# A change to a kernel

A Trainium2 kernel in raw Bass. Each change is traced through the code before it is run; then its result is given, and at the end why.

## The inputs

From the reference program:

~~~python
kernel_name = 'mk_vit_tower_d1_tok_img1024_r4_8afc2c'
~~~

The reference program's inputs, by name, type and shape:

~~~text
x: float32 [64, 3, 96, 96]
L0_tok_ln1_w: float32 [768]
L0_tok_ln1_b: float32 [768]
L0_tok_lin_w: float32 [768, 256]
L0_tok_lin_b: float32 [256]
L0_tok_ln2_w: float32 [256]
L0_tok_ln2_b: float32 [256]
L0_tok_pos_embedding: float32 [1, 37, 256]
L0_tok_cls_token: float32 [1, 1, 256]
L0_attn_Wq: float32 [256, 256]
L0_attn_bq: float32 [256]
L0_attn_Wk: float32 [256, 256]
L0_attn_bk: float32 [256]
L0_attn_Wv: float32 [256, 256]
L0_attn_bv: float32 [256]
L0_attn_Wo: float32 [256, 256]
L0_attn_bo: float32 [256]
L0_ffn_Wg: float32 [256, 1024]
L0_ffn_bg: float32 [1024]
L0_ffn_Wu: float32 [256, 1024]
L0_ffn_bu: float32 [1024]
L0_ffn_Wd: float32 [1024, 256]
L0_ffn_bd: float32 [256]
L0_ffn_Wq: float32 [256, 512]
L0_ffn_keys: float32 [4, 64, 2, 64]
L0_ffn_down_embed: float32 [1024, 256]
L0_ffn_up_embed: float32 [1024, 256]
~~~

## The kernel

This version passes the check below. Parts that the changes do not touch are left out, as marked.

~~~python
from contextlib import ExitStack
import concourse.bass as bass
from concourse import mybir
F32 = mybir.dt.float32
BF16 = mybir.dt.bfloat16
ALU = mybir.AluOpType
ACT = mybir.ActivationFunctionType
AX = mybir.AxisListType.X
B, CH, IMG, P = 64, 3, 96, 16
NP_ = (IMG // P) ** 2
S = NP_ + 1
PD = P * P * CH
D = 256
H, DK = 16, 16
G = 3
R = G * S
C = R + 1
NA = -(-B // G)
KP = PD // 128
KD = D // 128
HC = H // KD
HB = H // 4
N = B * S
NB = -(-N // 128)
F = 1024
KF = F // 128
PH, NK, RET = 4, 64, 64
NE = 1024
XR = NE // NK
T8 = 8
EPS = 1e-5
BIG = 65536.0
def late(t, n):
    return not isinstance(t, int) or t >= n
def steps(engine, body, n, ahead, behind):
    first = -ahead
    lo = 4
    hi = n - ahead
    hi -= (hi - lo) % 2
    for t in range(first, lo):
        body(t // 2, t % 2, lambda k, t=t: 0 <= t + k < n)
    with engine.Fori(lo // 2, hi // 2) as j:
        for u in (0, 1):
            body(j, u, lambda k: True)
    for t in range(hi, n + behind):
        body(t // 2, t % 2, lambda k, t=t: 0 <= t + k < n)
def tile_at(j, u, k):
    q = u + k
    return 2 * j + q, j + q // 2, q % 2
def vit_tower(nc, I, out, h1_dram):
    with ExitStack() as ctx:
        def sb(name, shape, dt=F32):
            return ctx.enter_context(nc.sbuf_tensor(name, shape, dt))
        def sem(name):
            return ctx.enter_context(nc.semaphore(name))
        ident = sb("ident", [128, 128])
        nident = sb("nident", [C, C])
        headmask = sb("headmask", [128, HC])
# ... lines 59 to 66 left out
        wq = sb("wq", [128, KD, D])
        wk = sb("wk", [128, KD, D])
        wv = sb("wv", [128, KD, D])
        wo = sb("wo", [128, KD, D])
        bq = sb("bq", [128, KD])
        bk = sb("bk", [128, KD])
# ... lines 73 to 75 left out
        mask_b = sb("mask_b", [4, 2 * C + 2 * HB * C], BF16)
        sum_lhs = sb("sum_lhs", [C + 4, C], BF16)
# ... lines 78 to 98 left out
        rep_ready = sem("rep_ready")
# ... lines 100 to 105 left out
        with ExitStack() as ca:
            def sa(name, shape, dt=F32):
                return ca.enter_context(nc.sbuf_tensor(name, shape, dt))
            def pa(name, shape):
                return ca.enter_context(nc.psum_tensor(name, shape, F32))
# ... lines 111 to 128 left out
            qT = sa("qT", [128, KD, C])
            kT = sa("kT", [128, KD, C])
            qTb = sa("qTb", [128, KD, C], BF16)
            q_exp = sa("q_exp", [128, KD, HC, C])
            k_exp = sa("k_exp", [128, KD, HC, C], BF16)
            v_aug = sa("v_aug", [C, 2, H, DK + 1])
            mx = sa("mx", [C, H])
# ... lines 136 to 146 left out
            x_loaded = [ctx.enter_context(nc.semaphore(f"x_loaded{u}")) for u in (0, 1)]
            st1_ready = sem("st1_ready")
            mv1_ready = sem("mv1_ready")
            st2_ready = sem("st2_ready")
            mv2_ready = sem("mv2_ready")
            st3_ready = sem("st3_ready")
            mv3_ready = sem("mv3_ready")
            ve_ready = [ctx.enter_context(nc.semaphore(f"ve_ready{k}")) for k in range(3)]
# ... lines 155 to 161 left out
            y_ready = sem("y_ready")
# ... lines 163 to 166 left out
            hn_ready = sem("hn_ready")
            hnT_ps = sem("hnT_ps")
            hnT_ready = sem("hnT_ready")
            qk_ps = sem("qk_ps")
            v_ps = sem("v_ps")
            qk_ready = sem("qk_ready")
            qb_ready = sem("qb_ready")
            kexp_ready = sem("kexp_ready")
            qexp_ready = sem("qexp_ready")
            v_ready = sem("v_ready")
            s_ps = sem("s_ps")
            max_ready = sem("max_ready")
            diag_ready = sem("diag_ready")
            st_ps = sem("st_ps")
# ... lines 181 to 215 left out
            def _(sp):
                def load_x(t, j, u):
                    if late(t, 2):
                        sp.wait_ge(xn_ready, t - 1)
                    sp.dma_start(xin[:, u, :], I["x"][t, :, :]).then_inc(x_loaded[u], 16)
# ... lines 221 to 228 left out
                def body(j, u, has):
                    if has(4):
                        load_x(*tile_at(j, u, 4))
                    if has(-1):
                        store(*tile_at(j, u, -1))
# ... lines 234 to 239 left out
                for r in range(H // HB):
                    sp.dma_start(diag[C:C + 4, r * HB:(r + 1) * HB, :],
                                 mask_b[:, 2 * C + HB * C:2 * C + 2 * HB * C]
                                 .rearrange("p (a b) -> p a b", a=HB)).then_inc(mask_moved, 16)
                sp.wait_ge(const_c, 1)
                sp.dma_start(sum_lhs[C:C + 4, :], mask_b[:, C:2 * C]).then_inc(mask_moved, 16)
                steps(sp, body, NA, 4, 1)
                for u in (0, 1):
                    sp.wait_ge(h1_stored[u], 16 * ((NA + 1 - u) // 2))
            @block.gpsimd
            def _(pool):
                pool.memset(ln2_w[:, :], 0.0).then_inc(pos_zero, 1)
                pool.memset(pos_add[:, :], 0.0).then_inc(pos_zero, 1)
                pool.memset(pos[:, :], 0.0).then_inc(pos_zero, 1)
                pool.memset(sum_lhs[:, :], 1.0).then_inc(const_c, 1)
                pool.memset(eps[:, :], EPS).then_inc(const_f, 1)
                pool.memset(mhalf[:, :], -0.5).then_inc(const_f, 1)
                pool.wait_ge(const_f, 2)
                pool.wait_ge(w_a, n_loads_a)
                def make_rstd(k, t, var, dst):
                    pool.tensor_tensor(ve[:, k, :], var, eps[0:C, :], ALU.add).then_inc(ve_ready[k], 1)
                    pool.wait_ge(ve_ready[k], t + 1)
                    return pool.tensor_tensor(dst, ve[:, k, :], mhalf[0:C, :], ALU.pow)
                def body(j, u, has):
                    if has(1):
                        t, _, u1 = tile_at(j, u, 1)
                        pool.wait_ge(mv2_ready, t + 1)
                        make_rstd(1, t, mv2[:, u1, 1:2], rstd[:, 1, u1:u1 + 1]).then_inc(rstd2_ready, 1)
                    if has(3):
                        t, _, u3 = tile_at(j, u, 3)
                        pool.wait_ge(mv1_ready, t + 1)
                        make_rstd(0, t, mv1[:, u3, 1:2], rstd[:, 0, u3:u3 + 1]).then_inc(rstd1_ready, 1)
                    if has(1):
                        t, _, u1 = tile_at(j, u, 1)
                        pool.wait_ge(mv3_ready, t + 1)
                        make_rstd(2, t, mv3[:, u1, 1:2], rstd[:, 2, u1:u1 + 1]).then_inc(rstd3_ready, 1)
                    if has(0):
                        t = tile_at(j, u, 0)[0]
                        pool.wait_ge(max_ready, t + 1)
                        pool.tensor_tensor(diag[0:C, :, :],
                                           nident[:, :].unsqueeze(1).to_broadcast([C, H, C]),
                                           mx[:, :].unsqueeze(2).to_broadcast([C, H, C]),
                                           ALU.mult).then_inc(diag_ready, 1)
                    if has(1):
                        t, _, u1 = tile_at(j, u, 1)
                        pool.wait_ge(h_ready, t + 1)
                        if late(t, 2):
                            pool.wait_ge(h1_ready, t - 1)
                        pool.tensor_tensor(hb[:, u1, :], h[:, u1, :], bo[:, :], ALU.add).then_inc(hb_ready, 1)
                steps(pool, body, NA, 3, 1)
            @block.vector
            def _(dve):
                dve.wait_ge(w_a, n_loads_a)
                dve.tensor_copy(mask_b[:, :], mask_f[:, :]).then_inc(mask_ready, 1)
                dve.tensor_copy(ln1_b_rep[:, :, :],
                                ln1_b[:, :].unsqueeze(2).to_broadcast([128, KP, C])).then_inc(rep_ready, 1)
                dve.memset(v_aug[:, :, :, :], 1.0).then_inc(rep_ready, 1)
                dve.wait_ge(bias_ps, 1)
                dve.tensor_tensor(lin_bias[:, :], ps_l[0:C, 0:D], lin_bias[:, :], ALU.add).then_inc(rep_ready, 1)
                dve.tensor_tensor(lin_w[:, :, :], lin_w[:, :, :],
                                  ln1_w[:, :].unsqueeze(2).to_broadcast([128, KP, D]),
                                  ALU.mult).then_inc(fold_ready, 1)
                dve.wait_ge(w_b, n_loads_rows)
                dve.tensor_tensor(pos_add[:, :], pos_add[:, :], pos[:, :], ALU.add).then_inc(pos_ready, 1)
                dve.wait_ge(pos_ready, 1)
                dve.wait_ge(rep_ready, 3)
                def normalise(t, j, u):
                    dve.wait_ge(pv_ps, t + 1)
                    pv = ps_o[0:C, 0:H * (DK + 1)].rearrange("p (h d) -> p h d", h=H)
                    dve.reciprocal(rden[:, :], pv[:, :, DK]).then_inc(rden_ready, 1)
                    dve.wait_ge(rden_ready, t + 1)
                    dve.tensor_tensor(o[:, :].rearrange("p (h d) -> p h d", h=H), pv[:, :, 0:DK],
                                      rden[:, :].unsqueeze(2).to_broadcast([C, H, DK]),
                                      ALU.mult).then_inc(o_ready, 1)
                def row_max(t, j, u):
                    dve.wait_ge(s_ps, t + 1)
                    dve.tensor_reduce(mx[:, :], ps_s[0:C, :, 0:HB * C].rearrange("p b (h k) -> p b h k", h=HB),
                                      AX, ALU.max).then_inc(max_ready, 1)
                def residual(t, j, u):
                    dve.wait_ge(wo_ps, t + 1)
                    dve.wait_ge(hb_ready, t + 1)
                    if late(t, 2):
                        dve.wait_ge(h1_stored[u], 16 * j)
                    dve.tensor_tensor(h1[:, u, :], ps_o[0:C, 0:D], hb[:, u, :], ALU.add).then_inc(h1_ready, 1)
                def stats1(t, j, u):
                    dve.wait_ge(x_loaded[u], 16 * (j + 1))
                    dve.bn_stats(st1[:, u, 0:6], xin[:, u, 0:PD // 2])
                    if late(t, 3):
                        dve.wait_ge(st2_ready, t - 1)
                    dve.bn_stats(st1[:, u, 6:12], xin[:, u, PD // 2:PD]).then_inc(st1_ready, 1)
                def aggregate(ready, mv, st, done, t, u):
                    if isinstance(t, int):
                        dve.wait_ge(ready, t + 1)
                    dve.bn_aggr(mv[:, u, :], st[:, u, :]).then_inc(done, 1)
                def norm1(t, j, u):
                    dve.wait_ge(rstd1_ready, t + 1)
                    if late(t, 2):
                        dve.wait_ge(xT_ps, t - 1)
                        dve.wait_ge(st3_ready, t - 1)
                    dve.tensor_scalar(xn[:, u, :], xin[:, u, :], mv1[:, u, 0:1], rstd[:, 0, u:u + 1],
                                      ALU.subtract, ALU.mult).then_inc(xn_ready, 1)
                def embed(t, j, u):
                    dve.wait_ge(lin_ps, t + 1)
                    dve.tensor_tensor(y[:, :], ps_l[0:C, 0:D], lin_bias[:, :], ALU.add).then_inc(y_ready, 1)
                    dve.wait_ge(y_ready, t + 1)
                    dve.bn_stats(st2[:, u, :], y[:, :]).then_inc(st2_ready, 1)
                def layer_norm2(t, j, u):
                    if not isinstance(t, int):
                        dve.wait_ge(st1_ready, t + 3)
                    dve.wait_ge(rstd2_ready, t + 1)
                    dve.tensor_scalar(yn[:, :], y[:, :], mv2[:, u, 0:1], rstd[:, 1, u:u + 1],
                                      ALU.subtract, ALU.mult).then_inc(yn_ready, 1)
                def tokens(t, j, u):
                    dve.wait_ge(yn_ready, t + 1)
                    dve.tensor_tensor(yw[:, :], yn[:, :], ln2_w[:, :], ALU.mult).then_inc(yw_ready, 1)
                    dve.wait_ge(yw_ready, t + 1)
                    dve.tensor_tensor(h[:, u, :], yw[:, :], pos_add[:, :], ALU.add).then_inc(h_ready, 1)
                    dve.wait_ge(h_ready, t + 1)
                    dve.bn_stats(st3[:, u, :], h[:, u, :]).then_inc(st3_ready, 1)
                def norm3(t, j, u):
                    dve.wait_ge(rstd3_ready, t + 1)
                    dve.tensor_scalar(hn[:, :], h[:, u, :], mv3[:, u, 0:1], rstd[:, 2, u:u + 1],
                                      ALU.subtract, ALU.mult).then_inc(hn_ready, 1)
                def expand(t, j, u):
                    mask = headmask[:, :].unsqueeze(2).to_broadcast([128, HC, C])
                    dve.wait_ge(v_ps, t + 1)
                    dve.tensor_tensor(v_aug[:, u, :, 0:DK], ps_l[0:C, 0:D].rearrange("p (h d) -> p h d", h=H),
                                      bv[:, :].rearrange("p (h d) -> p h d", h=H), ALU.add).then_inc(v_ready, 1)
                    dve.wait_ge(qk_ready, t + 1)
                    for c in range(KD):
                        i = dve.tensor_tensor(k_exp[:, c, :, :], kT[:, c, :].unsqueeze(1).to_broadcast([128, HC, C]),
                                              mask, ALU.mult)
                    i.then_inc(kexp_ready, 1)
                    for c in range(KD):
                        i = dve.tensor_tensor(q_exp[:, c, :, :], qT[:, c, :].unsqueeze(1).to_broadcast([128, HC, C]),
                                              mask, ALU.mult)
                    i.then_inc(qexp_ready, 1)
                def body(j, u, has):
                    t1, u1 = tile_at(j, u, 1)[::2]
                    t3, u3 = tile_at(j, u, 3)[::2]
                    if has(1):
                        embed(*tile_at(j, u, 1))
                    if has(3):
                        stats1(*tile_at(j, u, 3))
                    if has(1):
                        aggregate(st2_ready, mv2, st2, mv2_ready, t1, u1)
                    if has(-1):
                        normalise(*tile_at(j, u, -1))
                    if has(1):
                        layer_norm2(*tile_at(j, u, 1))
                    if has(3):
                        aggregate(st1_ready, mv1, st1, mv1_ready, t3, u3)
                    if has(1):
                        tokens(*tile_at(j, u, 1))
                    if has(3):
                        norm1(*tile_at(j, u, 3))
                    if has(1):
                        aggregate(st3_ready, mv3, st3, mv3_ready, t1, u1)
                    if has(0):
                        row_max(*tile_at(j, u, 0))
                    if has(1):
                        norm3(*tile_at(j, u, 1))
                    if has(-1):
                        residual(*tile_at(j, u, -1))
                    if has(1):
                        expand(*tile_at(j, u, 1))
                steps(dve, body, NA, 3, 1)
            @block.scalar
            def _(act):
                def copy_xT(t, j, u):
                    act.wait_ge(xT_ps, t + 1)
                    if late(t, 1):
                        act.wait_ge(lin_ps, t)
                    act.activation(xT[:, 0:4, :], ps_x[:, 0:4 * C].rearrange("p (k c) -> p k c", k=4), ACT.Copy)
                    act.activation(xT[:, 4:KP, :], ps_y[:, 0:2 * C].rearrange("p (k c) -> p k c", k=2),
                                   ACT.Copy).then_inc(xT_ready, 1)
                def copy_oT(t, j, u):
                    act.wait_ge(oT_ps, t + 1)
                    act.activation(oT[:, :, :], ps_o[:, 0:KD * C].rearrange("p (k c) -> p k c", k=KD),
                                   ACT.Copy).then_inc(oT_ready, 1)
                def copy_hnT(t, j, u):
                    act.wait_ge(hnT_ps, t + 1)
                    act.activation(hnT[:, :, :], ps_y[:, 0:KD * C].rearrange("p (k c) -> p k c", k=KD),
                                   ACT.Copy).then_inc(hnT_ready, 1)
                def exp_scores(t, j, u):
                    act.wait_ge(st_ps, t + 1)
                    for b in range(4):
                        i = act.activation(pT[:, b * HB:(b + 1) * HB, :],
                                           ps_s[0:C, b, 0:HB * C].rearrange("p (h q) -> p h q", h=HB),
                                           ACT.Exp, scale=float(DK) ** -0.5)
                    i.then_inc(p_ready, 1)
                def copy_qk(t, j, u):
                    act.wait_ge(qk_ps, t + 1)
                    if late(t, 1):
                        act.wait_ge(qexp_ready, t)
                    for c in range(KD):
                        act.activation(kT[:, c, :], ps_x[:, (KD + c) * C:(KD + c + 1) * C], ACT.Identity,
                                       bias=bk[:, c:c + 1])
                    for c in range(KD):
                        i = act.activation(qT[:, c, :], ps_x[:, c * C:(c + 1) * C], ACT.Identity,
                                           bias=bq[:, c:c + 1])
                    i.then_inc(qk_ready, 1)
                    act.wait_ge(qk_ready, t + 1)
                    act.activation(qTb[:, :, :], qT[:, :, :], ACT.Copy).then_inc(qb_ready, 1)
                def body(j, u, has):
                    if has(-1):
                        copy_oT(*tile_at(j, u, -1))
                    if has(2):
                        copy_xT(*tile_at(j, u, 2))
                    if has(1):
                        copy_hnT(*tile_at(j, u, 1))
                    if has(0):
                        exp_scores(*tile_at(j, u, 0))
                    if has(1):
                        copy_qk(*tile_at(j, u, 1))
# ... lines 455 to 460 left out
            def _(pe):
                pe.wait_ge(w_a, n_loads_a)
                pe.wait_ge(rep_ready, 1)
                for k in range(KP):
                    i = pe.matmul(ps_l[0:C, 0:D], ln1_b_rep[:, k, :], lin_w[:, k, :], start=k == 0, stop=k == KP - 1)
                i.then_inc(bias_ps, 1)
                pe.wait_ge(mask_moved, 16 * (H // HB + 1))
                def transpose_x(t, j, u):
                    pe.wait_ge(xn_ready, t + 1)
# ... lines 470 to 475 left out
                def transpose_o(t, j, u):
                    pe.wait_ge(o_ready, t + 1)
                    for k in range(KD):
                        i = pe.transpose(ps_o[:, k * C:(k + 1) * C], o[:, k * 128:(k + 1) * 128], ident[0:C, 0:C])
                    i.then_inc(oT_ps, 1)
                def scores_for_max(t, j, u):
                    pe.wait_ge(kexp_ready, t + 1)
                    pe.wait_ge(qb_ready, t + 1)
                    if late(t, 1):
                        pe.wait_ge(p_ready, t)
                    for b in range(4):
                        c, s0 = b // 2, (b % 2) * HB
                        pe.matmul(ps_s[0:C, b, 0:HB * C], qTb[:, c, :], k_exp[:, c, s0:s0 + HB, :],
                                  start=True, stop=False)
                        i = pe.matmul(ps_s[0:C, b, 0:HB * C], mask_b[:, 0:C], mask_b[:, 2 * C:2 * C + HB * C],
                                      start=False, stop=True)
                    i.then_inc(s_ps, 1)
                def project_o(t, j, u):
                    pe.wait_ge(oT_ready, t + 1)
                    for k in range(KD):
                        i = pe.matmul(ps_o[0:C, 0:D], oT[:, k, :], wo[:, k, :], start=k == 0, stop=k == KD - 1)
                    i.then_inc(wo_ps, 1)
                def scores(t, j, u):
                    pe.wait_ge(qexp_ready, t + 1)
                    pe.wait_ge(max_ready, t + 1)
                    for b in range(4):
                        c, s0 = b // 2, (b % 2) * HB
                        pe.matmul(ps_s[0:C, b, 0:HB * C], kT[:, c, :], q_exp[:, c, s0:s0 + HB, :],
                                  start=True, stop=False)
                def transpose_hn(t, j, u, has_next):
                    if has_next:
                        pe.wait_ge(xT_ready, t + 2)
                    pe.wait_ge(hn_ready, t + 1)
                    for k in range(KD):
                        i = pe.transpose(ps_y[:, k * C:(k + 1) * C], hn[:, k * 128:(k + 1) * 128], ident[0:C, 0:C])
                    i.then_inc(hnT_ps, 1)
                def shift(t, j, u):
                    pe.wait_ge(diag_ready, t + 1)
                    for b in range(4):
                        i = pe.matmul(ps_s[0:C, b, 0:HB * C], sum_lhs[:, :], diag[:, b * HB:(b + 1) * HB, :],
                                      start=False, stop=True)
                    i.then_inc(st_ps, 1)
                def project_qkv(t, j, u):
                    pe.wait_ge(hnT_ready, t + 1)
                    for k in range(KD):
                        i = pe.matmul(ps_l[0:C, 0:D], hnT[:, k, :], wv[:, k, :], start=k == 0, stop=k == KD - 1)
                    i.then_inc(v_ps, 1)
                    for w, at in ((wk, KD), (wq, 0)):
                        for m in range(KD):
                            for k in range(KD):
                                i = pe.matmul(ps_x[:, (at + m) * C:(at + m + 1) * C],
                                              w[:, k, m * 128:(m + 1) * 128], hnT[:, k, :],
                                              start=k == 0, stop=k == KD - 1)
                    i.then_inc(qk_ps, 1)
                def linear(t, k):
                    if k == 0:
                        pe.wait_ge(xT_ready, t + 1)
                        if late(t, 1):
                            pe.wait_ge(v_ready, t)
                        else:
                            pe.wait_ge(fold_ready, 1)
                    i = pe.matmul(ps_l[0:C, 0:D], xT[:, k, :], lin_w[:, k, :], start=k == 0, stop=k == KP - 1)
                    if k == KP - 1:
                        i.then_inc(lin_ps, 1)
                def weighted_values(t, u, n):
                    if n == 0:
                        pe.wait_ge(p_ready, t + 1)
                        pe.wait_ge(v_ready, t + 1)
                        if late(t, 1):
                            pe.wait_ge(h1_ready, t)
                    i = pe.matmul(ps_o[0:C, n * (DK + 1):(n + 1) * (DK + 1)], pT[:, n, :],
                                  v_aug[:, u, n, :], start=True, stop=True)
                    if n == H - 1:
                        i.then_inc(pv_ps, 1)
                def body(j, u, has):
                    if has(0):
                        scores_for_max(*tile_at(j, u, 0))
                    if has(-1):
                        transpose_o(*tile_at(j, u, -1))
                    if has(2):
                        transpose_x(*tile_at(j, u, 2))
                    if has(-1):
                        project_o(*tile_at(j, u, -1))
                    if has(0):
                        scores(*tile_at(j, u, 0))
                    if has(1):
                        transpose_hn(*tile_at(j, u, 1), has(2))
                    if has(0):
                        shift(*tile_at(j, u, 0))
                    if has(1):
                        project_qkv(*tile_at(j, u, 1))
                    t0, t2 = tile_at(j, u, 0)[0], tile_at(j, u, 2)[0]
                    n = 0
                    for k in range(KP):
                        if has(2):
                            linear(t2, k)
                        m = 2 if k < 3 else 3
                        while has(0) and (n < H if k == KP - 1 else m):
                            weighted_values(t0, u, n)
                            n += 1
                            m -= 1
                steps(pe, body, NA, 3, 1)
        with ExitStack() as cb:
            def sbb(name, shape, dt=F32):
                return cb.enter_context(nc.sbuf_tensor(name, shape, dt))
            def pb(name, shape):
                return cb.enter_context(nc.psum_tensor(name, shape, F32))
# ... lines 583 to 628 left out
            q = {n: cb.enter_context(nc.semaphore("b_" + n)) for n in names}
# ... lines 630 to 632 left out
            def rows_at(t):
                return N - 128 if isinstance(t, int) and t == NB - 1 else t * 128
            @block.sync
            def _(sp):
                def load_h(t, j, u):
                    if late(t, 2):
                        sp.wait_ge(q["hf_ready"], t - 1)
                        sp.wait_ge(q["hxb_ready"], t - 1)
                    sp.dma_start(hx[:, u, :], h1_dram[bass.ds(rows_at(t), 128), :]).then_inc(h_loaded[u], 16)
                def store(t, j, u):
                    sp.wait_ge(q["res_ready"], t + 1)
                    new = N - (NB - 1) * 128 if isinstance(t, int) and t == NB - 1 else 128
                    sp.dma_start(out[bass.ds(rows_at(t) + 128 - new, new), :],
                                 res[128 - new:128, u, :]).then_inc(stored[u], 16)
                def body(j, u, has):
                    if has(2):
                        load_h(*tile_at(j, u, 2))
                    if has(-1):
                        store(*tile_at(j, u, -1))
# ... lines 652 to 654 left out
            @block.gpsimd
            def _(pool):
                def body(j, u, has):
                    if has(1):
                        t, tj, tu = tile_at(j, u, 1)
                        pool.wait_ge(q["mvf_ready"], t + 1)
                        pool.tensor_tensor(vef[:, :], mvf[:, tu, 1:2], eps[:, :], ALU.add).then_inc(q["vef_ready"], 1)
                        pool.wait_ge(q["vef_ready"], t + 1)
                        pool.tensor_tensor(rstdf[:, tu:tu + 1], vef[:, :], mhalf[:, :],
                                           ALU.pow).then_inc(q["rstdf_ready"], 1)
                        if late(t, 2):
                            pool.wait_ge(q["res_ready"], t - 1)
                        pool.tensor_tensor(hxb[:, tu, :], hx[:, tu, :], bd[:, :], ALU.add).then_inc(q["hxb_ready"], 1)
                steps(pool, body, NB, 2, 1)
            @block.vector
            def _(dve):
                dve.tensor_scalar(bg_half[:, :], bg[:, :], 0.5, None, ALU.mult).then_inc(q["w2_ready"], 1)
                dve.wait_ge(q["simw_ps"], 1)
                dve.tensor_copy(simw[:, :, :], ps_g[:, :, :]).then_inc(q["simw_ready"], 1)
                def stats(t, j, u):
                    dve.wait_ge(h_loaded[u], 16 * (j + 1))
                    dve.bn_stats(stf[:, u, :], hx[:, u, :]).then_inc(q["stf_ready"], 1)
                def aggregate(t, j, u):
                    if isinstance(t, int):
                        dve.wait_ge(q["stf_ready"], t + 1)
                    dve.bn_aggr(mvf[:, u, :], stf[:, u, :]).then_inc(q["mvf_ready"], 1)
                def norm(t, j, u):
                    dve.wait_ge(q["rstdf_ready"], t + 1)
                    if late(t, 1):
                        dve.wait_ge(q["hfT_ps"], t)
                    dve.tensor_scalar(hf[:, :], hx[:, u, :], mvf[:, u, 0:1], rstdf[:, u:u + 1],
                                      ALU.subtract, ALU.mult).then_inc(q["hf_ready"], 1)
                def expert_silu(t, j, u):
                    if not isinstance(t, int):
# ... lines 689 to 693 left out
                    dve.scalar_tensor_tensor(silu2[:, :], de_t[:, :], 1.0, ps_e[:, :, :].rearrange("p a b -> p (a b)"),
                                             ALU.add, ALU.mult).then_inc(q["silu_ready"], 1)
                def top_keys(t, j, u):
                    for p in range(2):
                        for n in range(PH):
                            i = dve.max(top[:, p, n, :], sims[:, u, p, n, :])
                    i.then_inc(q["top_ready"], 1)
# ... lines 701 to 706 left out
                def best_pairs(t, j, u):
                    for n in range(PH):
                        i = dve.max(best[:, n, :], grid[:, n, :, :].rearrange("p a b -> p (a b)"))
                    i.then_inc(q["best_ready"], 1)
                def relative(t, j, u):
                    dve.wait_ge(q["best_ready"], t + 1)
                    dve.tensor_scalar(neg_m[:, :], best[:, :, 0], -1.0, None, ALU.mult).then_inc(q["negm_ready"], 1)
                    dve.tensor_tensor(rel[:, :, :], best[:, :, :],
                                      best[:, :, 0:1].to_broadcast([128, PH, T8]),
                                      ALU.subtract).then_inc(q["rel_ready"], 1)
                def normaliser(t, j, u):
                    dve.wait_ge(q["erel_ready"], t + 1)
                    dve.tensor_reduce(zsum[:, :], erel[:, :, :], AX, ALU.add).then_inc(q["z_ready"], 1)
                    dve.wait_ge(q["z_ready"], t + 1)
                    dve.reciprocal(rz[:, :], zsum[:, :]).then_inc(q["rz_ready"], 1)
# ... lines 722 to 728 left out
                def pick(t, j, u, n):
                    dve.wait_ge(q["epair_ready"], PH * t + n + 1)
                    dve.scalar_tensor_tensor(pair[:, n, :, :].rearrange("p a b -> p (a b)"),
                                             pair[:, n, :, :].rearrange("p a b -> p (a b)"), best[:, n, T8 - 1:T8],
                                             epair[:, n, :, :].rearrange("p a b -> p (a b)"),
                                             ALU.is_ge, ALU.mult, accum_out=picked[:, n:n + 1]).then_inc(q["picked_ready"], 1)
                def combine(t, j, u, n):
                    dve.wait_ge(q["picked_ready"], PH * t + n + 1)
                    flat = pair[:, n, :, :].rearrange("p a b -> p (a b)")
                    if n == 0:
                        dve.wait_ge(q["rz_ready"], t + 1)
                        dve.tensor_scalar(coef[:, 0, :], flat, rz[:, 0:1], None, ALU.mult).then_inc(q["coef_step"], 1)
                    else:
                        dve.wait_ge(q["coef_step"], PH * t + n)
                        dve.scalar_tensor_tensor(coef[:, n % 2, :], flat, rz[:, n:n + 1], coef[:, 1 - n % 2, :],
                                                 ALU.mult, ALU.add).then_inc(q["coef_step"], 1)
                def rest_of(t, j, u):
                    dve.wait_ge(q["picked_ready"], PH * t + PH)
# ... lines 747 to 760 left out
                def mlp_a(t, j, u):
                    dve.wait_ge(q["gate_t_ready"], t + 1)
                    dve.scalar_tensor_tensor(act_a[:, :, :], gate_t[:, u, :, :], 1.0, gate[:, u, :, :],
                                             ALU.add, ALU.mult).then_inc(q["act_ready"], 1)
# ... lines 765 to 777 left out
                def body(j, u, has):
                    now, nxt, prv = tile_at(j, u, 0), tile_at(j, u, 1), tile_at(j, u, -1)
                    if has(1):
                        stats(*nxt)
                    if has(0):
                        expert_silu(*now)
                    if has(1):
                        aggregate(*nxt)
                    if has(0):
                        top_keys(*now)
                    if has(1):
                        norm(*nxt)
                    if has(0):
                        pair_sums(*now, 0)
                        top_pairs(*now)
                        pair_sums(*now, 1)
                        pair_sums(*now, 2)
                        best_pairs(*now)
                        relative(*now)
                        pair_sums(*now, 3)
                        mlp_a(*now)
                    if has(-1):
                        result(*prv)
                    if has(0):
                        mlp_b(*now)
                        normaliser(*now)
                        pick(*now, 0)
                        pick(*now, 1)
                        combine(*now, 0)
                        pick(*now, 2)
                        combine(*now, 1)
                        pick(*now, 3)
                        combine(*now, 2)
                        rest_of(*now)
                        combine(*now, 3)
                        weights(*now)
# ... lines 814 to 857 left out
                def body(j, u, has):
                    now, nxt = tile_at(j, u, 0), tile_at(j, u, 1)
                    if has(1):
                        front(*nxt)
                    if has(0):
                        exps(*now)
                    if has(1):
                        expert_tanh(*nxt)
                        gate_up(*nxt)
                    if has(0):
                        copy_wT(*now)
# ... lines 869 to 928 left out
                def body(j, u, has):
                    now, nxt = tile_at(j, u, 0), tile_at(j, u, 1)
                    if has(1):
                        transpose_h(*nxt)
                        similarities(*nxt)
                        experts(*nxt)
                        gate_up(*nxt)
                    if has(0):
                        mlp_out(*now)
                        transpose_w(*now, has(1))
                        experts_out(*now)
                steps(pe, body, NB, 2, 1)
_WEIGHTS = None
def kernel(**inputs):
# ... lines 943 to 946 left out
    def rows(w):
        return np.ascontiguousarray(w.reshape(-1, 128, w.shape[1]).transpose(1, 0, 2))
    def cols(b):
        return np.ascontiguousarray(b.reshape(-1, 128).T)
# ... lines 951 to 963 left out
    mask = np.concatenate([
        np.concatenate([ones, image_q]), np.concatenate([ones, image]),
        np.tile(np.concatenate([far, near_k]), (1, HB)), np.tile(np.concatenate([far, near_q]), (1, HB)),
# ... lines 967 to 989 left out
    args = {k[3:]: nc.dram_tensor(k, v.shape, F32, kind="ExternalInput").ap() for k, v in feeds.items()}
    out = nc.dram_tensor("out", (N, D), F32, kind="ExternalOutput").ap()
    h1_dram = nc.dram_tensor("h1_dram", (N, D), F32, kind="Internal").ap()
# ... lines 993 to 996 left out
~~~

## The check

Each version is built for the chip and then run in the instruction-level simulator with its race detector on. The run must end, and the outputs must be finite and agree with the reference within bounds. A version can fail by a data race, a semaphore race, a deadlock, NaN or inf, wrong values, a read of memory that it has not written, or a refusal by the build. The simulator fills memory that was never written with NaN and refuses most reads of bytes that still belong to an earlier tile. The race detector takes semaphore waits and drains, with what follows from them, as order. Queue order serves between TensorE's matmuls and transposes, except in the row-tile case below; on another engine it does not order a compute instruction's write after an earlier compute instruction's read, whatever the distance. It also counts as data races, when nothing orders them, two engines on one PSUM bank and 32-partition quadrant, reads included; two matmuls from different row tiles of one tiling mode into one bank and quadrant; and two Pool instructions in which different Q7 cores both read or both write the same 16 partitions, the cores being counted from each operand's start partition. A wait on an engine's compute instruction covers its earlier compute instructions. Most reads of SBUF or PSUM bytes last written under another tensor's name are refused, padding included.

## Change 1, to the kernel above

~~~diff
--- before.py
+++ after.py
@@ -129,6 +129,8 @@
             qT = sa("qT", [128, KD, C])
             kT = sa("kT", [128, KD, C])
             qTb = sa("qTb", [128, KD, C], BF16)
+            kTb = sa("kTb", [128, KD, C], BF16)
+            headmask_b = sa("headmask_b", [128, HC, C], BF16)
             q_exp = sa("q_exp", [128, KD, HC, C])
             k_exp = sa("k_exp", [128, KD, HC, C], BF16)
             v_aug = sa("v_aug", [C, 2, H, DK + 1])
@@ -167,7 +169,9 @@
             hn_ready = sem("hn_ready")
             hnT_ps = sem("hnT_ps")
             hnT_ready = sem("hnT_ready")
-            qk_ps = sem("qk_ps")
+            k_ps = sem("k_ps")
+            q_ps = sem("q_ps")
+            kb_ready = sem("kb_ready")
             v_ps = sem("v_ps")
             qk_ready = sem("qk_ready")
             qb_ready = sem("qb_ready")
@@ -265,6 +269,15 @@
                         t, _, u1 = tile_at(j, u, 1)
                         pool.wait_ge(mv2_ready, t + 1)
                         make_rstd(1, t, mv2[:, u1, 1:2], rstd[:, 1, u1:u1 + 1]).then_inc(rstd2_ready, 1)
+                    if has(0):
+                        t = tile_at(j, u, 0)[0]
+                        for half in (0, 1):
+                            heads = slice(half * H // 2, (half + 1) * H // 2)
+                            pool.wait_ge(max_ready, 4 * t + 2 * half + 2)
+                            pool.tensor_tensor(diag[0:C, heads, :],
+                                               nident[:, :].unsqueeze(1).to_broadcast([C, H // 2, C]),
+                                               mx[:, heads].unsqueeze(2).to_broadcast([C, H // 2, C]),
+                                               ALU.mult).then_inc(diag_ready, 1)
                     if has(3):
                         t, _, u3 = tile_at(j, u, 3)
                         pool.wait_ge(mv1_ready, t + 1)
@@ -273,13 +286,6 @@
                         t, _, u1 = tile_at(j, u, 1)
                         pool.wait_ge(mv3_ready, t + 1)
                         make_rstd(2, t, mv3[:, u1, 1:2], rstd[:, 2, u1:u1 + 1]).then_inc(rstd3_ready, 1)
-                    if has(0):
-                        t = tile_at(j, u, 0)[0]
-                        pool.wait_ge(max_ready, t + 1)
-                        pool.tensor_tensor(diag[0:C, :, :],
-                                           nident[:, :].unsqueeze(1).to_broadcast([C, H, C]),
-                                           mx[:, :].unsqueeze(2).to_broadcast([C, H, C]),
-                                           ALU.mult).then_inc(diag_ready, 1)
                     if has(1):
                         t, _, u1 = tile_at(j, u, 1)
                         pool.wait_ge(h_ready, t + 1)
@@ -302,40 +308,47 @@
                 dve.wait_ge(w_b, n_loads_rows)
                 dve.tensor_tensor(pos_add[:, :], pos_add[:, :], pos[:, :], ALU.add).then_inc(pos_ready, 1)
                 dve.wait_ge(pos_ready, 1)
-                dve.wait_ge(rep_ready, 3)
-                def normalise(t, j, u):
+                dve.tensor_copy(headmask_b[:, :, :],
+                                headmask[:, :].unsqueeze(2).to_broadcast([128, HC, C])).then_inc(rep_ready, 1)
+                dve.wait_ge(rep_ready, 4)
+                def aggregate(ready, mv, st, done, t, u):
+                    if isinstance(t, int):
+                        dve.wait_ge(ready, t + 1)
+                    dve.bn_aggr(mv[:, u, :], st[:, u, :]).then_inc(done, 1)
+                def normaliser(t, j, u):
+                    if not isinstance(t, int):
+                        dve.wait_ge(st2_ready, t + 3)
                     dve.wait_ge(pv_ps, t + 1)
                     pv = ps_o[0:C, 0:H * (DK + 1)].rearrange("p (h d) -> p h d", h=H)
                     dve.reciprocal(rden[:, :], pv[:, :, DK]).then_inc(rden_ready, 1)
+                def normalise(t, j, u):
                     dve.wait_ge(rden_ready, t + 1)
+                    pv = ps_o[0:C, 0:H * (DK + 1)].rearrange("p (h d) -> p h d", h=H)
                     dve.tensor_tensor(o[:, :].rearrange("p (h d) -> p h d", h=H), pv[:, :, 0:DK],
                                       rden[:, :].unsqueeze(2).to_broadcast([C, H, DK]),
                                       ALU.mult).then_inc(o_ready, 1)
                 def row_max(t, j, u):
-                    dve.wait_ge(s_ps, t + 1)
-                    dve.tensor_reduce(mx[:, :], ps_s[0:C, :, 0:HB * C].rearrange("p b (h k) -> p b h k", h=HB),
-                                      AX, ALU.max).then_inc(max_ready, 1)
+                    for b in range(4):
+                        dve.wait_ge(s_ps, 4 * t + b + 1)
+                        dve.tensor_reduce(mx[:, b * HB:(b + 1) * HB],
+                                          ps_s[0:C, b, 0:HB * C].rearrange("p (h k) -> p h k", h=HB),
+                                          AX, ALU.max).then_inc(max_ready, 1)
                 def residual(t, j, u):
                     dve.wait_ge(wo_ps, t + 1)
                     dve.wait_ge(hb_ready, t + 1)
                     if late(t, 2):
                         dve.wait_ge(h1_stored[u], 16 * j)
+                    if not isinstance(t, int):
+                        dve.wait_ge(st3_ready, t + 3)
                     dve.tensor_tensor(h1[:, u, :], ps_o[0:C, 0:D], hb[:, u, :], ALU.add).then_inc(h1_ready, 1)
                 def stats1(t, j, u):
                     dve.wait_ge(x_loaded[u], 16 * (j + 1))
                     dve.bn_stats(st1[:, u, 0:6], xin[:, u, 0:PD // 2])
-                    if late(t, 3):
-                        dve.wait_ge(st2_ready, t - 1)
                     dve.bn_stats(st1[:, u, 6:12], xin[:, u, PD // 2:PD]).then_inc(st1_ready, 1)
-                def aggregate(ready, mv, st, done, t, u):
-                    if isinstance(t, int):
-                        dve.wait_ge(ready, t + 1)
-                    dve.bn_aggr(mv[:, u, :], st[:, u, :]).then_inc(done, 1)
                 def norm1(t, j, u):
                     dve.wait_ge(rstd1_ready, t + 1)
                     if late(t, 2):
                         dve.wait_ge(xT_ps, t - 1)
-                        dve.wait_ge(st3_ready, t - 1)
                     dve.tensor_scalar(xn[:, u, :], xin[:, u, :], mv1[:, u, 0:1], rstd[:, 0, u:u + 1],
                                       ALU.subtract, ALU.mult).then_inc(xn_ready, 1)
                 def embed(t, j, u):
@@ -344,14 +357,15 @@
                     dve.wait_ge(y_ready, t + 1)
                     dve.bn_stats(st2[:, u, :], y[:, :]).then_inc(st2_ready, 1)
                 def layer_norm2(t, j, u):
-                    if not isinstance(t, int):
-                        dve.wait_ge(st1_ready, t + 3)
                     dve.wait_ge(rstd2_ready, t + 1)
                     dve.tensor_scalar(yn[:, :], y[:, :], mv2[:, u, 0:1], rstd[:, 1, u:u + 1],
                                       ALU.subtract, ALU.mult).then_inc(yn_ready, 1)
-                def tokens(t, j, u):
+                def weigh(t, j, u):
+                    if not isinstance(t, int):
+                        dve.wait_ge(st1_ready, t + 3)
                     dve.wait_ge(yn_ready, t + 1)
                     dve.tensor_tensor(yw[:, :], yn[:, :], ln2_w[:, :], ALU.mult).then_inc(yw_ready, 1)
+                def tokens(t, j, u):
                     dve.wait_ge(yw_ready, t + 1)
                     dve.tensor_tensor(h[:, u, :], yw[:, :], pos_add[:, :], ALU.add).then_inc(h_ready, 1)
                     dve.wait_ge(h_ready, t + 1)
@@ -360,48 +374,57 @@
                     dve.wait_ge(rstd3_ready, t + 1)
                     dve.tensor_scalar(hn[:, :], h[:, u, :], mv3[:, u, 0:1], rstd[:, 2, u:u + 1],
                                       ALU.subtract, ALU.mult).then_inc(hn_ready, 1)
+                def copy_hnT(t, j, u):
+                    dve.wait_ge(hnT_ps, t + 1)
+                    dve.tensor_copy(hnT[:, :, :],
+                                    ps_y[:, 0:KD * C].rearrange("p (k c) -> p k c", k=KD)).then_inc(hnT_ready, 1)
                 def expand(t, j, u):
-                    mask = headmask[:, :].unsqueeze(2).to_broadcast([128, HC, C])
                     dve.wait_ge(v_ps, t + 1)
-                    dve.tensor_tensor(v_aug[:, u, :, 0:DK], ps_l[0:C, 0:D].rearrange("p (h d) -> p h d", h=H),
+                    dve.tensor_tensor(v_aug[:, u, :, 0:DK],
+                                      ps_y[0:C, KD * C:KD * C + D].rearrange("p (h d) -> p h d", h=H),
                                       bv[:, :].rearrange("p (h d) -> p h d", h=H), ALU.add).then_inc(v_ready, 1)
+                    dve.wait_ge(kb_ready, t + 1)
+                    for c in range(KD):
+                        i = dve.tensor_tensor(k_exp[:, c, :, :], kTb[:, c, :].unsqueeze(1).to_broadcast([128, HC, C]),
+                                              headmask_b[:, :, :], ALU.mult)
+                    i.then_inc(kexp_ready, 1)
                     dve.wait_ge(qk_ready, t + 1)
                     for c in range(KD):
-                        i = dve.tensor_tensor(k_exp[:, c, :, :], kT[:, c, :].unsqueeze(1).to_broadcast([128, HC, C]),
-                                              mask, ALU.mult)
-                    i.then_inc(kexp_ready, 1)
-                    for c in range(KD):
                         i = dve.tensor_tensor(q_exp[:, c, :, :], qT[:, c, :].unsqueeze(1).to_broadcast([128, HC, C]),
-                                              mask, ALU.mult)
+                                              headmask[:, :].unsqueeze(2).to_broadcast([128, HC, C]), ALU.mult)
                     i.then_inc(qexp_ready, 1)
                 def body(j, u, has):
                     t1, u1 = tile_at(j, u, 1)[::2]
                     t3, u3 = tile_at(j, u, 3)[::2]
                     if has(1):
                         embed(*tile_at(j, u, 1))
-                    if has(3):
-                        stats1(*tile_at(j, u, 3))
+                    if has(-1):
+                        normaliser(*tile_at(j, u, -1))
                     if has(1):
                         aggregate(st2_ready, mv2, st2, mv2_ready, t1, u1)
                     if has(-1):
                         normalise(*tile_at(j, u, -1))
+                    if has(0):
+                        row_max(*tile_at(j, u, 0))
                     if has(1):
                         layer_norm2(*tile_at(j, u, 1))
                     if has(3):
+                        stats1(*tile_at(j, u, 3))
+                    if has(1):
+                        weigh(*tile_at(j, u, 1))
+                    if has(3):
                         aggregate(st1_ready, mv1, st1, mv1_ready, t3, u3)
                     if has(1):
                         tokens(*tile_at(j, u, 1))
+                    if has(-1):
+                        residual(*tile_at(j, u, -1))
+                    if has(1):
+                        aggregate(st3_ready, mv3, st3, mv3_ready, t1, u1)
                     if has(3):
                         norm1(*tile_at(j, u, 3))
                     if has(1):
-                        aggregate(st3_ready, mv3, st3, mv3_ready, t1, u1)
-                    if has(0):
-                        row_max(*tile_at(j, u, 0))
-                    if has(1):
                         norm3(*tile_at(j, u, 1))
-                    if has(-1):
-                        residual(*tile_at(j, u, -1))
-                    if has(1):
+                        copy_hnT(*tile_at(j, u, 1))
                         expand(*tile_at(j, u, 1))
                 steps(dve, body, NA, 3, 1)
             @block.scalar
@@ -417,24 +440,25 @@
                     act.wait_ge(oT_ps, t + 1)
                     act.activation(oT[:, :, :], ps_o[:, 0:KD * C].rearrange("p (k c) -> p k c", k=KD),
                                    ACT.Copy).then_inc(oT_ready, 1)
-                def copy_hnT(t, j, u):
-                    act.wait_ge(hnT_ps, t + 1)
-                    act.activation(hnT[:, :, :], ps_y[:, 0:KD * C].rearrange("p (k c) -> p k c", k=KD),
-                                   ACT.Copy).then_inc(hnT_ready, 1)
                 def exp_scores(t, j, u):
-                    act.wait_ge(st_ps, t + 1)
                     for b in range(4):
+                        act.wait_ge(st_ps, 4 * t + b + 1)
                         i = act.activation(pT[:, b * HB:(b + 1) * HB, :],
                                            ps_s[0:C, b, 0:HB * C].rearrange("p (h q) -> p h q", h=HB),
                                            ACT.Exp, scale=float(DK) ** -0.5)
                     i.then_inc(p_ready, 1)
                 def copy_qk(t, j, u):
-                    act.wait_ge(qk_ps, t + 1)
+                    act.wait_ge(k_ps, t + 1)
                     if late(t, 1):
                         act.wait_ge(qexp_ready, t)
                     for c in range(KD):
+                        i = act.activation(kTb[:, c, :], ps_x[:, (KD + c) * C:(KD + c + 1) * C], ACT.Identity,
+                                           bias=bk[:, c:c + 1])
+                    i.then_inc(kb_ready, 1)
+                    for c in range(KD):
                         act.activation(kT[:, c, :], ps_x[:, (KD + c) * C:(KD + c + 1) * C], ACT.Identity,
                                        bias=bk[:, c:c + 1])
+                    act.wait_ge(q_ps, t + 1)
                     for c in range(KD):
                         i = act.activation(qT[:, c, :], ps_x[:, c * C:(c + 1) * C], ACT.Identity,
                                            bias=bq[:, c:c + 1])
@@ -446,8 +470,6 @@
                         copy_oT(*tile_at(j, u, -1))
                     if has(2):
                         copy_xT(*tile_at(j, u, 2))
-                    if has(1):
-                        copy_hnT(*tile_at(j, u, 1))
                     if has(0):
                         exp_scores(*tile_at(j, u, 0))
                     if has(1):
@@ -487,9 +509,8 @@
                         c, s0 = b // 2, (b % 2) * HB
                         pe.matmul(ps_s[0:C, b, 0:HB * C], qTb[:, c, :], k_exp[:, c, s0:s0 + HB, :],
                                   start=True, stop=False)
-                        i = pe.matmul(ps_s[0:C, b, 0:HB * C], mask_b[:, 0:C], mask_b[:, 2 * C:2 * C + HB * C],
-                                      start=False, stop=True)
-                    i.then_inc(s_ps, 1)
+                        pe.matmul(ps_s[0:C, b, 0:HB * C], mask_b[:, 0:C], mask_b[:, 2 * C:2 * C + HB * C],
+                                  start=False, stop=True).then_inc(s_ps, 1)
                 def project_o(t, j, u):
                     pe.wait_ge(oT_ready, t + 1)
                     for k in range(KD):
@@ -497,9 +518,9 @@
                     i.then_inc(wo_ps, 1)
                 def scores(t, j, u):
                     pe.wait_ge(qexp_ready, t + 1)
-                    pe.wait_ge(max_ready, t + 1)
                     for b in range(4):
                         c, s0 = b // 2, (b % 2) * HB
+                        pe.wait_ge(max_ready, 4 * t + b + 1)
                         pe.matmul(ps_s[0:C, b, 0:HB * C], kT[:, c, :], q_exp[:, c, s0:s0 + HB, :],
                                   start=True, stop=False)
                 def transpose_hn(t, j, u, has_next):
@@ -510,28 +531,29 @@
                         i = pe.transpose(ps_y[:, k * C:(k + 1) * C], hn[:, k * 128:(k + 1) * 128], ident[0:C, 0:C])
                     i.then_inc(hnT_ps, 1)
                 def shift(t, j, u):
-                    pe.wait_ge(diag_ready, t + 1)
                     for b in range(4):
-                        i = pe.matmul(ps_s[0:C, b, 0:HB * C], sum_lhs[:, :], diag[:, b * HB:(b + 1) * HB, :],
-                                      start=False, stop=True)
-                    i.then_inc(st_ps, 1)
+                        if b % 2 == 0:
+                            pe.wait_ge(diag_ready, 2 * t + b // 2 + 1)
+                        pe.matmul(ps_s[0:C, b, 0:HB * C], sum_lhs[:, :], diag[:, b * HB:(b + 1) * HB, :],
+                                  start=False, stop=True).then_inc(st_ps, 1)
                 def project_qkv(t, j, u):
                     pe.wait_ge(hnT_ready, t + 1)
                     for k in range(KD):
-                        i = pe.matmul(ps_l[0:C, 0:D], hnT[:, k, :], wv[:, k, :], start=k == 0, stop=k == KD - 1)
+                        i = pe.matmul(ps_y[0:C, KD * C:KD * C + D], hnT[:, k, :], wv[:, k, :],
+                                      start=k == 0, stop=k == KD - 1)
                     i.then_inc(v_ps, 1)
-                    for w, at in ((wk, KD), (wq, 0)):
+                    for w, at, done in ((wk, KD, k_ps), (wq, 0, q_ps)):
                         for m in range(KD):
                             for k in range(KD):
                                 i = pe.matmul(ps_x[:, (at + m) * C:(at + m + 1) * C],
                                               w[:, k, m * 128:(m + 1) * 128], hnT[:, k, :],
                                               start=k == 0, stop=k == KD - 1)
-                    i.then_inc(qk_ps, 1)
+                        i.then_inc(done, 1)
                 def linear(t, k):
                     if k == 0:
                         pe.wait_ge(xT_ready, t + 1)
                         if late(t, 1):
-                            pe.wait_ge(v_ready, t)
+                            pe.wait_ge(y_ready, t)
                         else:
                             pe.wait_ge(fold_ready, 1)
                     i = pe.matmul(ps_l[0:C, 0:D], xT[:, k, :], lin_w[:, k, :], start=k == 0, stop=k == KP - 1)
@@ -558,22 +580,21 @@
                         project_o(*tile_at(j, u, -1))
                     if has(0):
                         scores(*tile_at(j, u, 0))
+                        shift(*tile_at(j, u, 0))
                     if has(1):
                         transpose_hn(*tile_at(j, u, 1), has(2))
-                    if has(0):
-                        shift(*tile_at(j, u, 0))
+                    t0, t2 = tile_at(j, u, 0)[0], tile_at(j, u, 2)[0]
+                    if has(2):
+                        for k in range(2):
+                            linear(t2, k)
                     if has(1):
                         project_qkv(*tile_at(j, u, 1))
-                    t0, t2 = tile_at(j, u, 0)[0], tile_at(j, u, 2)[0]
-                    n = 0
-                    for k in range(KP):
+                    for k in range(2, KP):
                         if has(2):
                             linear(t2, k)
-                        m = 2 if k < 3 else 3
-                        while has(0) and (n < H if k == KP - 1 else m):
-                            weighted_values(t0, u, n)
-                            n += 1
-                            m -= 1
+                        if has(0):
+                            for n in range((k - 2) * H // (KP - 2), (k - 1) * H // (KP - 2)):
+                                weighted_values(t0, u, n)
                 steps(pe, body, NA, 3, 1)
         with ExitStack() as cb:
             def sbb(name, shape, dt=F32):
~~~

### Trace

1. The diff, hunk by hunk.
- New SBUF tensors `kTb` [128,2,112] bf16 and `headmask_b` [128,8,112] bf16.
- `qk_ps` is replaced by `k_ps` and `q_ps`; `kb_ready` is new.
- Pool: `diag` is written in two halves, earlier in the body; it waits `max_ready` 4t+2 and 4t+4, and `diag_ready` counts 2 per tile. The old block is removed.
- DVE prologue: copy into `headmask_b`, `rep_ready` target 4.
- `normaliser` is split from `normalise`. `row_max` goes bank by bank, with `s_ps` and `max_ready` at 4 per tile. The `st1/st2/st3_ready` waits move to `weigh`, `normaliser` and `residual`.
- `copy_hnT` moves from ACT to DVE. `expand` reads v from `ps_y` columns KD*C onward and builds `k_exp` from `kTb`. The DVE body is reordered.
- ACT: `exp_scores` waits per bank. `copy_qk` waits `k_ps`, writes `kTb` and `kT`, then waits `q_ps`.
- PE: per-bank increments of `s_ps` and `st_ps`. v goes to `ps_y`. The k and q groups signal separately. `linear` waits `y_ready`. The body is reordered.

2. Numbers. S=37, R=111, C=112, KD=2, KP=6, HC=8, HB=4, NA=22. The new SBUF use is 448 + 1792 bytes per partition, which is small.

3. Geometry of `ps_x`. `project_qkv` writes k at `ps_x[:, (at + m) * C:(at + m + 1) * C]` with at=2: columns 224-335 and 336-447. It writes q with at=0: columns 0-111 and 112-223. All four outputs cover 128 partitions. The Trainium skill, page "PSUM — Partial Sum Buffer", gives a bank as 2 KiB per partition, 512 fp32. The allocation of `ps_x` is left out (lines 136 to 146). Columns 0-447 span 1792 bytes, so a bank-aligned `ps_x` holds k and q in one bank.

Could the halves lie in two banks? `ps_s` uses 4 banks, and `ps_x`, `ps_y`, `ps_l` and `ps_o` are four further tensors, each with a matmul output up to 256 or 272 columns wide. That accounts for the 8 banks at one each. Columns 224-335 must also stay inside one bank per matmul. A bank edge exactly at column 224 would need a start offset of 1152 bytes, which the printed lines give no sign of.

4. PE order in `project_qkv(t)`. Two v matmuls, then four k matmuls ending in `i.then_inc(done, 1)` with done=`k_ps`, then four q matmuls into `ps_x` with no wait in between, then `q_ps`.

5. ACT side, tile t=0. `act.wait_ge(k_ps, t + 1)` passes at k_ps=1, as soon as the fourth k matmul completes. `late(0, 1)` is false, so nothing else is waited on. ACT then reads `ps_x[:, (KD + c) * C:(KD + c + 1) * C]` four times, twice for `kTb` and twice for `kT`. The line `act.wait_ge(q_ps, t + 1)` comes only after those four reads.

Question: does anything order these reads against the q matmuls? On ACT, the earlier waits in that body are `xT_ps` and `lin_ps`, whose PE instructions precede the q group. On PE, the last wait before the q matmuls is `hnT_ready`, a DVE signal issued before any of these ACT reads. Neither direction has an edge.

So TensorE writes columns 0-223 while ScalarE reads columns 224-447 of the same bank, on all four quadrants. The same PSUM page states that disjoint columns of one bank and quadrant still collide, and the check counts two engines on one bank and quadrant as a data race. The old `act.wait_ge(qk_ps, t + 1)` followed the last q matmul, and that edge is gone.

For a middle tile the extra wait `qexp_ready >= t` covers the previous tile's `expand` only. This is a PSUM bank conflict on every tile, first at tile 0 in step -1.

6. Can anything stop the run before that point? Step -3: DVE runs stats1(0), aggregate with the integer-t wait on `st1_ready` 1, and norm1(0) after Pool's `rstd1_ready`. Step -2: PE runs transpose_x(0), ACT copy_xT(0), PE linear(0, 0..5). Step -1: DVE runs embed(0), aggregate, layer_norm2, weigh, tokens and norm3. PE runs transpose_x(1), then transpose_hn(0) after `xT_ready` 2, then linear(1, 0) after `y_ready` 1, which embed(0) supplied. DVE's copy_hnT(0) then releases project_qkv(0). Every wait is met, so step 5 is reached. The body of `transpose_x` is partly left out.

7. `ps_y` holds hnT at columns 0-223 and v at 224-479, within 512. The v matmul waits `hnT_ready` t+1, which follows DVE's read of the bank. `transpose_hn` waits `xT_ready` t+2, after ACT's copy_xT read.

Next step, `transpose_x` writes `ps_y` again. Is expand's v read finished? PE first waits `kexp_ready` t+1 in `scores_for_max`, incremented by a DVE instruction after the v add, and that covers it from step 0 onward. In step -1, transpose_x(1) precedes v(0). The `start=True` on v clears bits only, and the transposes are already copied out.

8. `ps_l`. linear(t) overwrites after `pe.wait_ge(y_ready, t)`, the increment on embed(t-1)'s read. project_qkv sits between k=1 and k=2 of the `ps_l` group but writes other banks, so the group's bits survive.

9. `ps_s` counts, t=5. PE raises `s_ps` to 21..24, and row_max waits 21..24, each on its own bank b. scores waits `max_ready` 21..24 before rewriting bank b. Pool waits 22 and 24 for heads 0-7 and 8-15. shift waits `diag_ready` 11 and 12. exp waits `st_ps` 21..24 and reads bank b while PE works on bank b+1. `scores_for_max` waits `p_ready` t before the next overwrite. For t=21 the targets reach 88 and 44, matching the totals.

10. Moved DVE waits, loop step T. normaliser(T-1) waits `st2_ready` T+2, the count after embed(T+1). weigh(T+1) waits `st1_ready` T+4, the count after stats1(T+3). residual(T-1) waits `st3_ready` T+2, the count after tokens(T+1). Each sits just before its aggregate, and integer steps wait inside `aggregate`. The loop runs T=4..17, where all three producers exist.

11. New names. `headmask_b` is written in the prologue and covered by `rep_ready` 4. `kTb` is written by ACT before `kb_ready` t+1, and its rewrite follows `qexp_ready` t, issued after the `k_exp` reads. weighted_values takes n in 0-3, 4-7, 8-11 and 12-15, all 16 heads. Pool and PE form no cycle: row_max(T) precedes layer_norm2(T+1) on DVE, and Pool's `rstd2_ready` needs only `mv2_ready`, issued earlier.

12. Weighing. The counts agree, and no deadlock or unwritten read was found. One fault stands: ACT's reads of the k columns of `ps_x`, released by `k_ps`, are unordered against the q matmuls into the same bank. The missing edge does not depend on the schedule and is met at tile 0. The remaining doubt is the unprinted allocation of `ps_x`. The forecast is a data race by PSUM bank conflict.

Verdict before the run: it fails with a data race (chance of passing: 4 in 100).

### Result

The version failed with a data race.

~~~text
PsumBankConflict: PSUM bank conflict (core 0): Activation READ(ps_x) and the earlier PE WRITE(ps_x) both use PSUM bank 0, partitions 0-31, and nothing orders them: the earlier instruction is PE instruction #38 and engine Activation is only synchronized with PE instructions through #34.
Prior Instruction I-1329 :  PE Matmult out=[dt.float32@ps_x_set+112:[[512, 128], [1, 112]]] in=[dt.float32@hnT_set+112:[[224, 128], [1, 112]], dt.float32@wq_set+384:[[512, 128], [1, 128]]] start_tensor_calc=False stop_tensor_calc=True tile_size=(128, 128) tile_position=(0, 0)  update:S[q_ps]++1
Current Instruction I-1000 : ACT Activation wait:S[k_ps]>=1 out=[dt.bfloat16@kTb_set:[[224, 128], [1, 112]]] in=[dt.float32@ps_x_set+224:[[512, 128], [1, 112]], dt.float32@bk_set:[[2, 128], [1, 1]], 1, 0] func=ActivationFunctionType.Identity 
~~~

## Trying a fix

Step 5 found this fault. The ACT read of `ps_x` from column 224 is I-1000, released by `k_ps` at 1 and synchronized through PE #34. The q matmul I-1329, PE #38, writes column 112 onward of bank 0 and increments `q_ps`, which ACT has not yet awaited.

~~~diff
--- before.py
+++ after.py
@@ -449,5 +449,5 @@
                     i.then_inc(p_ready, 1)
                 def copy_qk(t, j, u):
-                    act.wait_ge(k_ps, t + 1)
+                    act.wait_ge(q_ps, t + 1)
                     if late(t, 1):
                         act.wait_ge(qexp_ready, t)
@@ -459,5 +459,4 @@
                         act.activation(kT[:, c, :], ps_x[:, (KD + c) * C:(KD + c + 1) * C], ACT.Identity,
                                        bias=bk[:, c:c + 1])
-                    act.wait_ge(q_ps, t + 1)
                     for c in range(KD):
                         i = act.activation(qT[:, c, :], ps_x[:, c * C:(c + 1) * C], ACT.Identity,
~~~

The last q matmul increments `q_ps`, so all ACT reads of `ps_x` now follow both groups. PE needs nothing from ACT between the k and q groups, so the earlier wait adds no cycle. The next write of `ps_x` follows `qb_ready`. The bf16 k copy still comes first and keeps `kb_ready`; `k_ps` merely counts. The remaining risk is a fault that the first one hid in the reordered bodies, where the counts and bank orders recount cleanly. Chance of passing: 88 in 100.

The patched version passed the check.

The pass confirms that waiting on `q_ps` before the k reads orders them after both groups. The patch cures the fault, though it was not run on a chip. It gives up the overlap of the k copies, and so of the start of `k_exp`, with the q matmuls. A PE wait before the q group for the end of the `kT` copies, with both ACT waits kept as in change 1, would be another place (not run).

"all ACT reads of `ps_x`" is false: `copy_xT` reads it earlier.

## Why change 1 failed

The Trainium skill, "PSUM — Partial Sum Buffer", and the check decide this alike: two engines on one bank and quadrant collide, reads included, even at disjoint columns. In the passing kernel `act.wait_ge(qk_ps, t + 1)` followed the last q matmul and protected every k read.

By that page, an overlap on a chip raises `PSUM_COLLISION` (status 1004) and mostly corrupts the read (not run).

The trace in hindsight. Step 5 decided it, with the right cause, and the pass of the patched version agrees.

Step 3 is false in one phrase: "each with a matmul output up to 256 or 272 columns wide". The printed outputs into `ps_x` are 112 wide, and 272 is 16 outputs of 17 columns in `ps_o`.

Step 3 rested on the left-out allocation of `ps_x`, the doubt repeated in step 12. The message settles it: rows of 512 fp32, with both accesses in bank 0. Step 8 ("writes other banks") also rested on left-out allocations, and steps 6 and 7 on the partly left-out `transpose_x`. No second fault was named, and the patched version met none.

To carry over. When one semaphore after several matmul groups is split so that a reader starts early, list the TensorE writes that follow the earlier increment. Check whether any of them lands in the PSUM bank and quadrant being read, whatever the columns, with no wait that orders it against the read.
